# A change to a kernel

A Trainium2 kernel in Tile for eight cores. Each change is traced through the code before it is run; then its result is given, and at the end why.

## The reference

~~~python
import numpy as np
import jax
import jax.numpy as jnp
def _softmax(x, axis=-1):
    return jax.nn.softmax(x, axis=axis)
def _gelu(x):
    return jax.nn.gelu(x, approximate=True)
def _silu(x):
    return jax.nn.silu(x)
def _sigmoid(x):
    return jax.nn.sigmoid(x)
def _layernorm(x, axis=-1, eps=1e-05):
    m = jnp.mean(x, axis=axis, keepdims=True)
    v = jnp.var(x, axis=axis, keepdims=True)
    return (x - m) / jnp.sqrt(v + eps)
def _scatter_add(tgt, idx, src, axis=0):
    return tgt.at[idx].add(src)
def _segment_sum(src, seg, n):
    return jax.ops.segment_sum(src, seg, n)
kernel_name = 'mk_xattn_ffn_d1_seqx_r4_a539ad'
def setup_float32(seed: int=0):
    np.random.seed(seed)
    _w = jnp.asarray
    def _rec_inputs():
        import jax
        import jax.numpy as jnp
        _rk = jax.random.key(0)
        x = 0.0003765 + 1 * jax.random.normal(jax.random.fold_in(_rk, 1), (8, 256, 512), jnp.float32)
        _lenS = 256 - jax.random.randint(jax.random.fold_in(_rk, 7), (8,), 0, max(1, 256 // 4) + 1, jnp.int32)
        _lenS2 = 256 - jax.random.randint(jax.random.fold_in(_rk, 8), (8,), 0, max(1, 256 // 4) + 1, jnp.int32)
        _ctx_2048P = jax.random.normal(jax.random.fold_in(_rk, 11), (8, 16, 512), jnp.float32)
        _ctx_2048c = jax.random.dirichlet(jax.random.fold_in(_rk, 511), 0.3 * jnp.ones((16,), jnp.float32), (8, 256))
        _ctx_2048t = jnp.einsum('bsk,bkd->bsd', _ctx_2048c, _ctx_2048P)
        _ctx_2048t = _ctx_2048t * jax.lax.rsqrt(jnp.mean(jnp.square(_ctx_2048t)) + 1e-12) * 0.953939
        ctx_2048 = -0.000292821 + 1.00034 * (_ctx_2048t + 0.3 * jax.random.normal(jax.random.fold_in(_rk, 611), (8, 256, 512), jnp.float32))
        return (x, ctx_2048)
    x, ctx_2048 = _rec_inputs()
    def _L0_xattn_setup():
        import jax, jax.numpy as jnp
        import numpy as np
        key = jax.random.key(0)
        k1, k2, k3, k4, k5 = jax.random.split(key, 5)
        B, D_MODEL, L = (2, 256, 512)
        HEAD_DIM = 8
        H = D_MODEL // HEAD_DIM
        return {'k': jax.random.normal(k1, (B, D_MODEL, L), dtype=jnp.float32), 'v': jax.random.normal(k2, (B, D_MODEL, L), dtype=jnp.float32), 'q': jax.random.normal(k3, (B, D_MODEL, L), dtype=jnp.float32), 'ssm_kernel': jax.random.normal(k4, (H, L), dtype=jnp.float32), 'D': jax.random.normal(k5, (H,), dtype=jnp.float32), 'head_dim': HEAD_DIM}
    _L0_xattn_all = _L0_xattn_setup()
    _L0_xattn_in = {k: v for k, v in _L0_xattn_all.items() if k in ('ssm_kernel', 'D')}
    del _L0_xattn_all
    def _L0_ffn_setup():
        import jax, jax.numpy as jnp
        import numpy as np
        HIDDEN = 512
        INTER = 2048
        BATCH, LOCAL_SEQ = (2, 1024)
        key = jax.random.key(0)
        k1, k2, k3 = jax.random.split(key, 3)
        h_shard = jax.random.normal(k1, (BATCH, LOCAL_SEQ, HIDDEN), dtype=jnp.float32)
        w_gate_up = jax.random.normal(k2, (2 * INTER, HIDDEN), dtype=jnp.float32) * 0.02
        w_down = jax.random.normal(k3, (HIDDEN, INTER), dtype=jnp.float32) * 0.02
        return {'h_shard': h_shard, 'w_gate_up': w_gate_up, 'w_down': w_down}
    _L0_ffn_all = _L0_ffn_setup()
    _L0_ffn_in = {k: v for k, v in _L0_ffn_all.items() if k in ('w_gate_up', 'w_down')}
    del _L0_ffn_all
    return {'x': x, 'ctx_2048': ctx_2048, 'L0_xattn_ssm_kernel': _L0_xattn_in['ssm_kernel'], 'L0_xattn_D': _L0_xattn_in['D'], 'L0_ffn_w_gate_up': _L0_ffn_in['w_gate_up'], 'L0_ffn_w_down': _L0_ffn_in['w_down']}
def reference_float32(x, ctx_2048, L0_xattn_ssm_kernel, L0_xattn_D, L0_ffn_w_gate_up, L0_ffn_w_down):
    import jax
    import jax.numpy as jnp
    def _L0_xattn_ref(k, v, q, ssm_kernel, D, head_dim):
        import jax, jax.numpy as jnp
        import numpy as np
        B, HD, L = k.shape
        H = HD // head_dim
        fft_size = 2 * L
        k_ = k.reshape(B, H, head_dim, L)
        v_ = v.reshape(B, H, head_dim, L)
        q_ = q.reshape(B, H, head_dim, L)
        kv = jnp.einsum('bhil,bhjl->bijhl', k_, v_)
        kv_f = jnp.fft.rfft(kv, n=fft_size)
        kernel_f = jnp.fft.rfft(ssm_kernel, n=fft_size)
        y = jnp.fft.irfft(kv_f * kernel_f, n=fft_size)[..., :L]
        out = y + kv * D[None, None, None, :, None]
        out = jnp.einsum('bijhl,bhil->bjhl', out, q_)
        out = jnp.transpose(out, (0, 2, 1, 3)).reshape(B, H * head_dim, L)
        return out.astype(k.dtype)
    def _L0_ffn_ref(h_shard, w_gate_up, w_down):
        import jax, jax.numpy as jnp
        import numpy as np
        HIDDEN = 512
        INTER = 2048
        BATCH, LOCAL_SEQ = (2, 1024)
        batch, local_seq, hidden = h_shard.shape
        gate_up = jnp.einsum('bsh,oh->bso', h_shard, w_gate_up)
        gate, up = jnp.split(gate_up, 2, axis=-1)
        h = jax.nn.silu(gate) * up
        out = jnp.einsum('bsi,hi->bsh', h, w_down)
        return out
    x = x + _L0_xattn_ref(ctx_2048, ctx_2048, _layernorm(x, axis=-1), L0_xattn_ssm_kernel, L0_xattn_D, 8)
    x = x + _L0_ffn_ref(_layernorm(x, axis=-1), L0_ffn_w_gate_up, L0_ffn_w_down)
    return x
_drawn_inputs = setup_float32
def setup_float32(seed=0):
    import zlib
    import numpy as np
    out = dict(_drawn_inputs(seed))
    spreads = {}
    factors = {'L0_ffn_w_gate_up': 8.0, 'L0_ffn_w_down': 8.0}
    for name, (base, spread) in spreads.items():
        noise = np.random.default_rng([zlib.crc32(name.encode()), seed]).standard_normal(out[name].shape)
        drawn = base * np.exp(spread * noise) if base else spread * noise
        out[name] = jnp.asarray(drawn.astype(out[name].dtype))
    for name, factor in factors.items():
        out[name] = (out[name] * factor).astype(out[name].dtype)
    return out
def setup_inputs():
    return {k: jnp.asarray(v).astype(jnp.bfloat16) for k, v in setup_float32(0).items()}
def reference(**inputs):
    out = reference_float32(**{k: v.astype(jnp.float32) for k, v in inputs.items()})
    return jax.tree.map(lambda v: v.astype(jnp.bfloat16), out)
~~~

## The kernel

This version passes the check below.

~~~python
import concourse.bass as bass
from concourse import mybir
from concourse.masks import make_identity
BF16 = mybir.dt.bfloat16
F32 = mybir.dt.float32
ALU = mybir.AluOpType
ACTF = mybir.ActivationFunctionType
EPS = 1e-5
GROUPS = [list(range(8))]
def input_shard_spec():
    ax = ("core_a", "core_b", "hbm")
    return {
        "x": (None, ax, None),
        "ctx_2048": (None, ax, None),
        "L0_xattn_ssm_kernel": (ax, None),
        "L0_xattn_D": (ax,),
        "L0_ffn_w_gate_up": (ax, None),
        "L0_ffn_w_down": (None, ax),
    }
def raw(ap, offset, dims):
    return bass.AP(tensor=ap.tensor, offset=ap.offset + offset, ap=[list(ap.ap[0])] + dims)
def kernel(tc, ins, outs):
    nc = tc.nc
    out = outs[0]
    x = ins["x"][:, :, :].rearrange("(t b) q l -> t q b l", t=2)
    ctx = ins["ctx_2048"][:, :, :].rearrange("(t b) q l -> t q b l", t=2)
    sk, dd = ins["L0_xattn_ssm_kernel"], ins["L0_xattn_D"]
    wgu = ins["L0_ffn_w_gate_up"][:, :].rearrange("(c p) h -> c p h", p=128)
    wd = ins["L0_ffn_w_down"][:, :].rearrange("(c p) i -> p c i", p=128)
    with tc.sbuf_pool(name="sbuf", bufs=1) as sb, tc.psum_pool(name="psum", bufs=1) as ps, \
            tc.tile_pool(name="dram", bufs=1, space=bass.MemoryType.DRAM) as dr:
        def tile(name, shape, dt=BF16, **kw):
            return sb.tile(shape, dt, name=name, **kw)
        def bank(name, shape, dt, tag, bufs):
            return ps.tile(shape, dt, name=name, tag=tag, bufs=bufs)
        ident = tile("ident", [128, 128])
        ctx_sb = [tile(f"ctx{t}", [128, 512]) for t in range(2)]
        x_sb = [tile(f"x{t}", [128, 512]) for t in range(2)]
        wg_sb = [tile(f"wg{c}", [128, 512]) for c in range(4)]
        wd_sb = tile("wd_sb", [128, 4, 256])
        d_bc = tile("d_bc", [128, 4])
        zero = tile("zero", [128, 512])
        pad = dr.tile([4, 256], BF16, name="pad")
        toepA = tile("toepA", [128, 4, 384])
        toep0 = tile("toep0", [128, 4, 128])
        mhalf = tile("mhalf", [128, 1], F32)
        scr = tile("scr", [128, 1])
        nc.vector.memset(zero[:], 0.0)
        nc.scalar.dma_start(out=pad[:, 0:128], in_=zero[0:4, 0:128])
        nc.sync.dma_start(out=pad[:, 128:256], in_=sk[:, 0:128])
        nc.sync.dma_start(out=ctx_sb[0][:], in_=ctx[0])
        nc.sync.dma_start(out=x_sb[0][:], in_=x[0])
        ska = sk[:]
        nc.sync.dma_start(out=toepA[:], in_=bass.AP(tensor=ska.tensor, offset=ska.offset + 1,
                                                    ap=[[1, 128], [512, 4], [1, 384]]))
        nc.scalar.dma_start(out=d_bc[:], in_=bass.AP(tensor=dd[:].tensor, offset=dd[:].offset, ap=[[0, 128], [1, 4]]))
        nc.scalar.activation(scr[:], zero[:, 0:1], ACTF.Silu)
        nc.sync.dma_start(out=wg_sb[0][:], in_=wgu[0])
        pa = pad[:]
        nc.sync.dma_start(out=toep0[:], in_=bass.AP(tensor=pa.tensor, offset=pa.offset + 1,
                                                    ap=[[1, 128], [256, 4], [1, 128]]))
        nc.sync.dma_start(out=ctx_sb[1][:], in_=ctx[1])
        for c in range(1, 4):
            nc.sync.dma_start(out=wg_sb[c][:], in_=wgu[c])
        nc.sync.dma_start(out=x_sb[1][:], in_=x[1])
        nc.sync.dma_start(out=wd_sb[:], in_=wd)
        make_identity(nc, ident[:])
        nc.gpsimd.memset(mhalf[:], -0.5)
        wp = bank("wp", [128, 512], F32, "yp", 3)
        for _ in range(6):
            nc.tensor.matmul(wp[:], zero[:, 0:128], zero[:], start=True, stop=True)
        wgT = [tile(f"wgT{c}", [128, 4, 128]) for c in range(4)]
        wdT = tile("wdT", [128, 2, 512])
        wgA = [tile(f"wgA{c}", [128, 8, 512]) for c in range(4)]
        wdA = tile("wdA", [128, 8, 1024])
        cols = [(0, 0, 512), (1, 0, 256), (1, 256, 256)]
        every = [tile(f"every{k}", [128, 8, n]) for k, (_, _, n) in enumerate(cols)]
        fin = [tile(f"fin{k}", [128, n]) for k, (_, _, n) in enumerate(cols)]
        k2 = [tile(f"k2_{t}", [128, 16, 64]) for t in range(2)]
        q2 = [tile(f"q2_{t}", [128, 16, 64]) for t in range(2)]
        kv = [tile(f"kv_{t}", [128, 16, 144]) for t in range(2)]
        x2 = [tile(f"x2_{t}", [128, 512], F32) for t in range(2)]
        xnT = [tile(f"xnT_{t}", [128, 4, 128]) for t in range(2)]
        hT = [tile(f"hT_{t}", [128, 16, 128]) for t in range(2)]
        with tc.collective(replica_groups=GROUPS, sems=8,
                           shared_outs=[a[:] for a in wgA] + [wdA[:]] + [e[:] for e in every]) as cc:
            def broadcast(k, dst, src):
                inc = cc.remote_dma_broadcast_einops(dst, src, remote_sem=cc.sems[k], repeat="R p f -> S p R f")
                cc.wait_inc(cc.sems[k], inc, acquire=[dst])
            def transpose4(src):
                pt = bank("pt", [128, 4, 128], BF16, "mix", 3)
                for b in range(4):
                    nc.tensor.transpose(pt[:, b, :], src(b), ident[:])
                return pt
            def rstd(stats, tag):
                mv = tile(f"mv{tag}", [128, 2], F32)
                ve = tile(f"ve{tag}", [128, 1], F32)
                rs = tile(f"rs{tag}", [128, 1], F32)
                nc.vector.bn_aggr(out=mv[:], in_=stats)
                nc.vector.tensor_scalar(out=ve[:], in0=mv[:, 1:2], scalar1=EPS, scalar2=None, op0=ALU.add)
                nc.gpsimd.tensor_tensor(out=rs[:], in0=ve[:], in1=mhalf[:], op=ALU.pow)
                return mv, rs
            def keys(t):
                cr = tile(f"cr{t}", [128, 4, 128])
                src = raw(ctx_sb[t][:], 127, [[128, 4], [-1, 128]])
                (nc.gpsimd if t else nc.vector).tensor_copy(out=cr[:], in_=src)
                pt = transpose4(lambda b: cr[:, b, :])
                v = pt[:].rearrange("p a (h e) -> p (a h) e", h=4)
                kk = k2[t]
                nc.vector.tensor_copy(out=kk[:, :, 0:32], in_=v)
                nc.scalar.copy(out=kk[:, :, 32:48], in_=v[:, :, 0:16])
                nc.scalar.activation(kv[t][:, :, 0:32], kk[:, :, 0:32], ACTF.Square)
                for d in range(1, 5):
                    n = 32 if d < 4 else 16
                    eng = nc.gpsimd if d == 4 or (t and d == 3) else nc.vector
                    eng.tensor_mul(out=kv[t][:, :, d * 32:d * 32 + n], in0=kk[:, :, 0:n], in1=kk[:, :, d * 4:d * 4 + n])
            def queries(t):
                st = tile(f"sta{t}", [128, 6], F32)
                nc.vector.bn_stats(out=st[:], in_=x_sb[t][:])
                mv, rs = rstd(st[:], f"a{t}")
                qn = tile(f"qn{t}", [128, 512])
                nc.vector.tensor_scalar(out=qn[:], in0=x_sb[t][:], scalar1=mv[:, 0:1], scalar2=rs[:],
                                        op0=ALU.subtract, op1=ALU.mult)
                pt = transpose4(lambda b: qn[:, b * 128:(b + 1) * 128])
                v = pt[:].rearrange("p a (h e) -> p (a h) e", h=4)
                nc.scalar.copy(out=q2[t][:, :, 0:32], in_=v)
                (nc.scalar.copy if t else nc.vector.tensor_copy)(out=q2[t][:, :, 32:64], in_=v)
            def weights_gu(c):
                pt = transpose4(lambda b: wg_sb[c][:, b * 128:(b + 1) * 128])
                nc.scalar.copy(out=wgT[c][:], in_=pt[:])
                broadcast(c, wgA[c][:], wgT[c][:].rearrange("p a b -> p (a b)"))
            def weights_down():
                for i in range(2):
                    pt = transpose4(lambda b: wd_sb[:, b, i * 128:(i + 1) * 128])
                    nc.scalar.copy(out=wdT[:, i], in_=pt[:].rearrange("p a b -> p (a b)"))
                broadcast(4, wdA[:], wdT[:].rearrange("p a b -> p (a b)"))
            def conv(t, lb, ys, y4):
                for hp in range(2):
                    yp = bank("yp", [128, 2, 144], F32, "yp", 3)
                    for hh in range(2):
                        h = hp * 2 + hh
                        for s in range(lb + 1):
                            w = toep0[:, h, :] if s == lb else toepA[:, h, (lb - s - 1) * 128:(lb - s) * 128]
                            nc.tensor.matmul(yp[:, hh, :], w, kv[t][:, s * 4 + h, :], start=(s == 0), stop=(s == lb))
                    hs = slice(2 * hp, 2 * hp + 2)
                    v = yp[:, :, 0:128].rearrange("p h (d e) -> p h d e", d=4)
                    nc.scalar.copy(out=ys[:, hs, :, 16:48], in_=v)
                    nc.scalar.copy(out=ys[:, hs, 1:4, 4:16], in_=v[:, :, 1:4, 20:32])
                    nc.scalar.copy(out=y4[:, hs, :], in_=yp[:, :, 128:144])
            def mix(t, lb, acc):
                ys = tile("ys", [128, 4, 4, 48], tag="ys", bufs=3)
                y4 = tile("y4", [128, 4, 16], tag="y4", bufs=3)
                conv(t, lb, ys, y4)
                pr = tile("pr", [128, 8, 128], tag="pr", bufs=3)
                q, y, z, p = q2[t][:, lb * 4:lb * 4 + 4, :], ys[:], y4[:], pr[:]
                nc.vector.tensor_mul(out=raw(p, 0, [[128, 4], [32, 4], [1, 32]]),
                                     in0=raw(q, 32, [[-4, 4], [64, 4], [1, 32]]),
                                     in1=raw(y, 16, [[44, 4], [192, 4], [1, 32]]))
                nc.vector.tensor_mul(out=raw(p, 640, [[128, 3], [32, 4], [1, 32]]),
                                     in0=raw(q, 4, [[4, 3], [64, 4], [1, 32]]),
                                     in1=raw(y, 64, [[48, 3], [192, 4], [1, 32]]))
                nc.vector.tensor_mul(out=raw(p, 512, [[32, 4], [16, 2], [1, 16]]),
                                     in0=raw(q, 16, [[64, 4], [16, 2], [1, 16]]),
                                     in1=raw(z, 0, [[16, 4], [0, 2], [1, 16]]))
                col = (lb % 2) * 128
                for m in range(8):
                    nc.tensor.matmul(acc[:, col:col + 128], pr[:, m, :], ident[:], start=False,
                                     stop=(m == 7), skip_group_check=True)
            def attention(t, after=lambda step: None):
                st = tile(f"stb{t}", [128, 2, 6], F32)
                accs = []
                for half in range(2):
                    acc = bank("acc", [128, 256], F32, "acc", 2)
                    accs.append(acc)
                    nc.tensor.matmul(acc[:], ident[:], x_sb[t][:, half * 256:(half + 1) * 256], start=True, stop=False,
                                     skip_group_check=True)
                    for lb in (2 * half, 2 * half + 1):
                        mix(t, lb, acc)
                        after(lb)
                    nc.vector.bn_stats(out=st[:, half, :], in_=acc[:])
                mv, rs = rstd(st[:], f"b{t}")
                nm = tile(f"nm{t}", [128, 1], F32)
                nc.vector.scalar_tensor_tensor(out=nm[:], in0=mv[:, 0:1], scalar=-1.0, in1=rs[:], op0=ALU.mult, op1=ALU.mult)
                xn = tile(f"xn{t}", [128, 512])
                nc.vector.tensor_scalar(out=xn[:, 0:256], in0=accs[0][:], scalar1=mv[:, 0:1], scalar2=rs[:],
                                        op0=ALU.subtract, op1=ALU.mult)
                nc.scalar.activation(xn[:, 256:512], accs[1][:], ACTF.Identity, bias=nm[:], scale=rs[:])
                pt = transpose4(lambda b: xn[:, b * 128:(b + 1) * 128])
                nc.scalar.copy(out=xnT[t][:, 0:2], in_=pt[:, 0:2])
                nc.vector.tensor_copy(out=xnT[t][:, 2:4], in_=pt[:, 2:4])
                for half in range(2):
                    nc.scalar.copy(out=x2[t][:, half * 256:(half + 1) * 256], in_=accs[half][:])
            def gate_up(t, c, gp):
                gu = bank("gu", [128, 2, 2, 128], F32, "mix", 3)
                for j in range(2):
                    for u in range(2):
                        for hb in range(4):
                            nc.tensor.matmul(gu[:, u, j, :], wgA[c][:, 2 * gp + j + 4 * u, hb * 128:(hb + 1) * 128],
                                             xnT[t][:, hb, :], start=(hb == 0), stop=(hb == 3))
                sg = tile("sg", [128, 2, 128], tag="sg", bufs=3)
                nc.scalar.activation(sg[:], gu[:, 0], ACTF.Silu)
                s = c * 4 + gp * 2
                nc.vector.tensor_mul(out=hT[t][:, s:s + 2, :], in0=sg[:], in1=gu[:, 1])
            def down(k):
                t, lo, n = cols[k]
                dn = bank("dn", [128, n], F32, "acc", 2)
                for s in range(16):
                    ib = (s % 4) * 4 + s // 4
                    o = (ib % 2) * 512 + lo
                    nc.tensor.matmul(dn[:], hT[t][:, s, :], wdA[:, ib // 2, o:o + n], start=(s == 0), stop=(s == 15))
                nc.vector.tensor_add(out=fin[k][:], in0=dn[:], in1=x2[t][:, lo:lo + n])
                broadcast(5 + k, every[k][:], fin[k][:])
                dst = out[t * 4:t * 4 + 4, :, lo:lo + n].rearrange("b (r q) l -> q b r l", r=8)
                nc.sync.dma_start(out=dst, in_=every[k][:])
            keys(0)
            queries(0)
            dI = tile("dI", [128, 4, 128])
            d_f = tile("d_f", [128, 4], F32)
            nc.gpsimd.tensor_copy(out=d_f[:], in_=d_bc[:])
            flip = raw(ident[:], 127, [[-1, 128]])
            for h in range(4):
                nc.gpsimd.tensor_scalar(out=dI[:, h, :], in0=flip, scalar1=d_f[:, h:h + 1], scalar2=None, op0=ALU.mult)
            nc.vector.tensor_add(out=toep0[:], in0=toep0[:], in1=dI[:])
            weights_gu(0)
            attention(0)
            for c in range(1, 4):
                weights_gu(c)
            weights_down()
            keys(1)
            queries(1)
            order = [(c, gp) for c in range(4) for gp in range(2)]
            it = iter(order)
            def filler(lb):
                for _ in range(2):
                    gate_up(0, *next(it))
            attention(1, filler)
            for c, gp in it:
                gate_up(0, c, gp)
            down(0)
            for c, gp in order:
                gate_up(1, c, gp)
            down(1)
            down(2)
~~~

## The check

Each version is built for the chip and then run in the instruction-level simulator with its race detector on. The run must end, and the outputs must be finite and agree with the reference within bounds. A version can fail by a data race, a semaphore race, a deadlock, NaN or inf, wrong values, a read of memory that it has not written, or a refusal by the build. The simulator fills memory that was never written with NaN and refuses most reads of bytes that still belong to an earlier tile. Tile gives a tile its slot at its first write; tiles of one tag take their slots in the order in which the code first writes them, while other ready work may be reordered; a deadlock over slots is found when the kernel is built.

## Change 1, to the kernel above

~~~diff
--- before.py
+++ after.py
@@ -27,7 +27,8 @@
     sk, dd = ins["L0_xattn_ssm_kernel"], ins["L0_xattn_D"]
     wgu = ins["L0_ffn_w_gate_up"][:, :].rearrange("(c p) h -> c p h", p=128)
     wd = ins["L0_ffn_w_down"][:, :].rearrange("(c p) i -> p c i", p=128)
-    with tc.sbuf_pool(name="sbuf", bufs=1) as sb, tc.psum_pool(name="psum", bufs=1) as ps, \
+    E = mybir.EngineType
+    with tc.manual_schedule(engines={E.PE, E.Activation, E.DVE, E.Pool, E.SP}), tc.sbuf_pool(name="sbuf", bufs=1) as sb, tc.psum_pool(name="psum", bufs=1) as ps, \
             tc.tile_pool(name="dram", bufs=1, space=bass.MemoryType.DRAM) as dr:
         def tile(name, shape, dt=BF16, **kw):
             return sb.tile(shape, dt, name=name, **kw)
@@ -45,27 +46,30 @@
         toep0 = tile("toep0", [128, 4, 128])
         mhalf = tile("mhalf", [128, 1], F32)
         scr = tile("scr", [128, 1])
+        z4 = tile("z4", [4, 128])
+        nc.vector.memset(z4[:], 0.0)
         nc.vector.memset(zero[:], 0.0)
-        nc.scalar.dma_start(out=pad[:, 0:128], in_=zero[0:4, 0:128])
+        nc.scalar.dma_start(out=pad[:, 0:128], in_=z4[:])
+        nc.sync.dma_start(out=ctx_sb[0][:], in_=ctx[0])
         nc.sync.dma_start(out=pad[:, 128:256], in_=sk[:, 0:128])
-        nc.sync.dma_start(out=ctx_sb[0][:], in_=ctx[0])
         nc.sync.dma_start(out=x_sb[0][:], in_=x[0])
         ska = sk[:]
         nc.sync.dma_start(out=toepA[:], in_=bass.AP(tensor=ska.tensor, offset=ska.offset + 1,
                                                     ap=[[1, 128], [512, 4], [1, 384]]))
-        nc.scalar.dma_start(out=d_bc[:], in_=bass.AP(tensor=dd[:].tensor, offset=dd[:].offset, ap=[[0, 128], [1, 4]]))
-        nc.scalar.activation(scr[:], zero[:, 0:1], ACTF.Silu)
         nc.sync.dma_start(out=wg_sb[0][:], in_=wgu[0])
         pa = pad[:]
         nc.sync.dma_start(out=toep0[:], in_=bass.AP(tensor=pa.tensor, offset=pa.offset + 1,
                                                     ap=[[1, 128], [256, 4], [1, 128]]))
         nc.sync.dma_start(out=ctx_sb[1][:], in_=ctx[1])
-        for c in range(1, 4):
+        nc.sync.dma_start(out=wg_sb[1][:], in_=wgu[1])
+        nc.sync.dma_start(out=x_sb[1][:], in_=x[1])
+        for c in range(2, 4):
             nc.sync.dma_start(out=wg_sb[c][:], in_=wgu[c])
-        nc.sync.dma_start(out=x_sb[1][:], in_=x[1])
         nc.sync.dma_start(out=wd_sb[:], in_=wd)
+        nc.scalar.activation(scr[:], zero[:, 0:1], ACTF.Silu)
         make_identity(nc, ident[:])
         nc.gpsimd.memset(mhalf[:], -0.5)
+        nc.gpsimd.dma_start(out=d_bc[:], in_=bass.AP(tensor=dd[:].tensor, offset=dd[:].offset, ap=[[0, 128], [1, 4]]))
         wp = bank("wp", [128, 512], F32, "yp", 3)
         for _ in range(6):
             nc.tensor.matmul(wp[:], zero[:, 0:128], zero[:], start=True, stop=True)
@@ -100,107 +104,138 @@
                 nc.vector.tensor_scalar(out=ve[:], in0=mv[:, 1:2], scalar1=EPS, scalar2=None, op0=ALU.add)
                 nc.gpsimd.tensor_tensor(out=rs[:], in0=ve[:], in1=mhalf[:], op=ALU.pow)
                 return mv, rs
-            def keys(t):
-                cr = tile(f"cr{t}", [128, 4, 128])
-                src = raw(ctx_sb[t][:], 127, [[128, 4], [-1, 128]])
-                (nc.gpsimd if t else nc.vector).tensor_copy(out=cr[:], in_=src)
-                pt = transpose4(lambda b: cr[:, b, :])
-                v = pt[:].rearrange("p a (h e) -> p (a h) e", h=4)
-                kk = k2[t]
-                nc.vector.tensor_copy(out=kk[:, :, 0:32], in_=v)
-                nc.scalar.copy(out=kk[:, :, 32:48], in_=v[:, :, 0:16])
-                nc.scalar.activation(kv[t][:, :, 0:32], kk[:, :, 0:32], ACTF.Square)
-                for d in range(1, 5):
-                    n = 32 if d < 4 else 16
-                    eng = nc.gpsimd if d == 4 or (t and d == 3) else nc.vector
-                    eng.tensor_mul(out=kv[t][:, :, d * 32:d * 32 + n], in0=kk[:, :, 0:n], in1=kk[:, :, d * 4:d * 4 + n])
-            def queries(t):
+            V, A, G = nc.vector, nc.scalar, nc.gpsimd
+            S = {}
+            def k_rev(t, eng):
+                S["cr", t] = tile(f"cr{t}", [128, 4, 128])
+                eng.tensor_copy(out=S["cr", t][:], in_=raw(ctx_sb[t][:], 127, [[128, 4], [-1, 128]]))
+            def k_tr(t):
+                pt = transpose4(lambda b: S["cr", t][:, b, :])
+                S["k", t] = pt[:].rearrange("p a (h e) -> p (a h) e", h=4)
+            def k_main(t):
+                V.tensor_copy(out=k2[t][:, :, 0:32], in_=S["k", t])
+            def k_dup(t):
+                A.copy(out=k2[t][:, :, 32:48], in_=S["k", t][:, :, 0:16])
+            def k_sq(t):
+                A.activation(kv[t][:, :, 0:32], k2[t][:, :, 0:32], ACTF.Square)
+            def k_mul(t, d, eng):
+                n = 32 if d < 4 else 16
+                eng.tensor_mul(out=kv[t][:, :, d * 32:d * 32 + n], in0=k2[t][:, :, 0:n], in1=k2[t][:, :, d * 4:d * 4 + n])
+            def q_stats(t):
                 st = tile(f"sta{t}", [128, 6], F32)
-                nc.vector.bn_stats(out=st[:], in_=x_sb[t][:])
-                mv, rs = rstd(st[:], f"a{t}")
-                qn = tile(f"qn{t}", [128, 512])
-                nc.vector.tensor_scalar(out=qn[:], in0=x_sb[t][:], scalar1=mv[:, 0:1], scalar2=rs[:],
-                                        op0=ALU.subtract, op1=ALU.mult)
-                pt = transpose4(lambda b: qn[:, b * 128:(b + 1) * 128])
-                v = pt[:].rearrange("p a (h e) -> p (a h) e", h=4)
-                nc.scalar.copy(out=q2[t][:, :, 0:32], in_=v)
-                (nc.scalar.copy if t else nc.vector.tensor_copy)(out=q2[t][:, :, 32:64], in_=v)
-            def weights_gu(c):
-                pt = transpose4(lambda b: wg_sb[c][:, b * 128:(b + 1) * 128])
-                nc.scalar.copy(out=wgT[c][:], in_=pt[:])
+                V.bn_stats(out=st[:], in_=x_sb[t][:])
+                S["q", t] = rstd(st[:], f"a{t}")
+            def q_norm(t):
+                mv, rs = S["q", t]
+                S["qn", t] = tile(f"qn{t}", [128, 512])
+                V.tensor_scalar(out=S["qn", t][:], in0=x_sb[t][:], scalar1=mv[:, 0:1], scalar2=rs[:],
+                                op0=ALU.subtract, op1=ALU.mult)
+            def q_tr(t):
+                pt = transpose4(lambda b: S["qn", t][:, b * 128:(b + 1) * 128])
+                S["qt", t] = pt[:].rearrange("p a (h e) -> p (a h) e", h=4)
+            def q_copy(t, half, copy):
+                copy(out=q2[t][:, :, half * 32:half * 32 + 32], in_=S["qt", t])
+            def w_tr(c):
+                S["w", c] = transpose4(lambda b: wg_sb[c][:, b * 128:(b + 1) * 128])
+            def w_send(c):
+                A.copy(out=wgT[c][:], in_=S["w", c][:])
                 broadcast(c, wgA[c][:], wgT[c][:].rearrange("p a b -> p (a b)"))
-            def weights_down():
-                for i in range(2):
-                    pt = transpose4(lambda b: wd_sb[:, b, i * 128:(i + 1) * 128])
-                    nc.scalar.copy(out=wdT[:, i], in_=pt[:].rearrange("p a b -> p (a b)"))
+            def wd_tr(i):
+                S["wd", i] = transpose4(lambda b: wd_sb[:, b, i * 128:(i + 1) * 128])
+            def wd_copy(i):
+                A.copy(out=wdT[:, i], in_=S["wd", i][:].rearrange("p a b -> p (a b)"))
+            def wd_send():
                 broadcast(4, wdA[:], wdT[:].rearrange("p a b -> p (a b)"))
-            def conv(t, lb, ys, y4):
+            def toep_diag():
+                dI = tile("dI", [128, 4, 128])
+                d3 = raw(d_bc[:], 0, [[1, 4], [0, 128]])
+                V.tensor_mul(out=dI[:], in0=raw(ident[:], 127, [[0, 4], [-1, 128]]), in1=d3)
+                S["dI"] = dI
+            def toep_add():
+                V.tensor_add(out=toep0[:], in0=toep0[:], in1=S["dI"][:])
+            def conv(t, lb, part):
+                if part != 1:
+                    S["yp", t, lb] = []
                 for hp in range(2):
-                    yp = bank("yp", [128, 2, 144], F32, "yp", 3)
+                    if part != 1:
+                        S["yp", t, lb].append(bank("yp", [128, 2, 144], F32, "yp", 3))
+                    yp = S["yp", t, lb][hp]
                     for hh in range(2):
                         h = hp * 2 + hh
                         for s in range(lb + 1):
+                            if (s == lb and part == 0) or (s < lb and part == 1):
+                                continue
                             w = toep0[:, h, :] if s == lb else toepA[:, h, (lb - s - 1) * 128:(lb - s) * 128]
-                            nc.tensor.matmul(yp[:, hh, :], w, kv[t][:, s * 4 + h, :], start=(s == 0), stop=(s == lb))
+                            nc.tensor.matmul(yp[:, hh, :], w, kv[t][:, s * 4 + h, :], start=(s == 0), stop=(s == lb),
+                                             skip_group_check=True)
+            def evac(t, lb):
+                ys = tile("ys", [128, 4, 4, 48], tag="ys", bufs=3)
+                y4 = tile("y4", [128, 4, 16], tag="y4", bufs=3)
+                S["y", t, lb] = ys, y4
+                for hp in range(2):
+                    yp = S["yp", t, lb][hp]
                     hs = slice(2 * hp, 2 * hp + 2)
                     v = yp[:, :, 0:128].rearrange("p h (d e) -> p h d e", d=4)
-                    nc.scalar.copy(out=ys[:, hs, :, 16:48], in_=v)
-                    nc.scalar.copy(out=ys[:, hs, 1:4, 4:16], in_=v[:, :, 1:4, 20:32])
-                    nc.scalar.copy(out=y4[:, hs, :], in_=yp[:, :, 128:144])
-            def mix(t, lb, acc):
-                ys = tile("ys", [128, 4, 4, 48], tag="ys", bufs=3)
-                y4 = tile("y4", [128, 4, 16], tag="y4", bufs=3)
-                conv(t, lb, ys, y4)
+                    A.copy(out=ys[:, hs, :, 16:48], in_=v)
+                    A.copy(out=ys[:, hs, 1:4, 4:16], in_=v[:, :, 1:4, 20:32])
+                    A.copy(out=y4[:, hs, :], in_=yp[:, :, 128:144])
+            def prod(t, lb):
+                ys, y4 = S["y", t, lb]
                 pr = tile("pr", [128, 8, 128], tag="pr", bufs=3)
+                S["pr", t, lb] = pr
                 q, y, z, p = q2[t][:, lb * 4:lb * 4 + 4, :], ys[:], y4[:], pr[:]
-                nc.vector.tensor_mul(out=raw(p, 0, [[128, 4], [32, 4], [1, 32]]),
-                                     in0=raw(q, 32, [[-4, 4], [64, 4], [1, 32]]),
-                                     in1=raw(y, 16, [[44, 4], [192, 4], [1, 32]]))
-                nc.vector.tensor_mul(out=raw(p, 640, [[128, 3], [32, 4], [1, 32]]),
-                                     in0=raw(q, 4, [[4, 3], [64, 4], [1, 32]]),
-                                     in1=raw(y, 64, [[48, 3], [192, 4], [1, 32]]))
-                nc.vector.tensor_mul(out=raw(p, 512, [[32, 4], [16, 2], [1, 16]]),
-                                     in0=raw(q, 16, [[64, 4], [16, 2], [1, 16]]),
-                                     in1=raw(z, 0, [[16, 4], [0, 2], [1, 16]]))
-                col = (lb % 2) * 128
+                V.tensor_mul(out=raw(p, 0, [[128, 4], [32, 4], [1, 32]]),
+                             in0=raw(q, 32, [[-4, 4], [64, 4], [1, 32]]),
+                             in1=raw(y, 16, [[44, 4], [192, 4], [1, 32]]))
+                V.tensor_mul(out=raw(p, 640, [[128, 3], [32, 4], [1, 32]]),
+                             in0=raw(q, 4, [[4, 3], [64, 4], [1, 32]]),
+                             in1=raw(y, 64, [[48, 3], [192, 4], [1, 32]]))
+                V.tensor_mul(out=raw(p, 512, [[32, 4], [16, 2], [1, 16]]),
+                             in0=raw(q, 16, [[64, 4], [16, 2], [1, 16]]),
+                             in1=raw(z, 0, [[16, 4], [0, 2], [1, 16]]))
+            def acc_x(t, half):
+                S["acc", t, half] = bank("acc", [128, 256], F32, "acc", 2)
+                nc.tensor.matmul(S["acc", t, half][:], ident[:], x_sb[t][:, half * 256:(half + 1) * 256],
+                                 start=True, stop=False, skip_group_check=True)
+            def red(t, lb):
+                acc, col = S["acc", t, lb // 2], (lb % 2) * 128
                 for m in range(8):
-                    nc.tensor.matmul(acc[:, col:col + 128], pr[:, m, :], ident[:], start=False,
+                    nc.tensor.matmul(acc[:, col:col + 128], S["pr", t, lb][:, m, :], ident[:], start=False,
                                      stop=(m == 7), skip_group_check=True)
-            def attention(t, after=lambda step: None):
-                st = tile(f"stb{t}", [128, 2, 6], F32)
-                accs = []
+            def n_stats(t, half):
+                if ("st", t) not in S:
+                    S["st", t] = tile(f"stb{t}", [128, 2, 6], F32)
+                V.bn_stats(out=S["st", t][:, half, :], in_=S["acc", t, half][:])
+            def n_rstd(t):
+                S["n", t] = rstd(S["st", t][:], f"b{t}")
+            def n_norm(t):
+                mv, rs = S["n", t]
+                nm = tile(f"nm{t}", [128, 1], F32)
+                xn = tile(f"xn{t}", [128, 512])
+                S["xn", t] = xn
+                V.scalar_tensor_tensor(out=nm[:], in0=mv[:, 0:1], scalar=-1.0, in1=rs[:], op0=ALU.mult, op1=ALU.mult)
+                A.activation(xn[:, 256:512], S["acc", t, 1][:], ACTF.Identity, bias=nm[:], scale=rs[:])
+                V.tensor_scalar(out=xn[:, 0:256], in0=S["acc", t, 0][:], scalar1=mv[:, 0:1], scalar2=rs[:],
+                                op0=ALU.subtract, op1=ALU.mult)
+            def n_tr(t):
+                pt = transpose4(lambda b: S["xn", t][:, b * 128:(b + 1) * 128])
+                A.copy(out=xnT[t][:, 0:2], in_=pt[:, 0:2])
+                V.tensor_copy(out=xnT[t][:, 2:4], in_=pt[:, 2:4])
+            def n_keep(t):
                 for half in range(2):
-                    acc = bank("acc", [128, 256], F32, "acc", 2)
-                    accs.append(acc)
-                    nc.tensor.matmul(acc[:], ident[:], x_sb[t][:, half * 256:(half + 1) * 256], start=True, stop=False,
-                                     skip_group_check=True)
-                    for lb in (2 * half, 2 * half + 1):
-                        mix(t, lb, acc)
-                        after(lb)
-                    nc.vector.bn_stats(out=st[:, half, :], in_=acc[:])
-                mv, rs = rstd(st[:], f"b{t}")
-                nm = tile(f"nm{t}", [128, 1], F32)
-                nc.vector.scalar_tensor_tensor(out=nm[:], in0=mv[:, 0:1], scalar=-1.0, in1=rs[:], op0=ALU.mult, op1=ALU.mult)
-                xn = tile(f"xn{t}", [128, 512])
-                nc.vector.tensor_scalar(out=xn[:, 0:256], in0=accs[0][:], scalar1=mv[:, 0:1], scalar2=rs[:],
-                                        op0=ALU.subtract, op1=ALU.mult)
-                nc.scalar.activation(xn[:, 256:512], accs[1][:], ACTF.Identity, bias=nm[:], scale=rs[:])
-                pt = transpose4(lambda b: xn[:, b * 128:(b + 1) * 128])
-                nc.scalar.copy(out=xnT[t][:, 0:2], in_=pt[:, 0:2])
-                nc.vector.tensor_copy(out=xnT[t][:, 2:4], in_=pt[:, 2:4])
-                for half in range(2):
-                    nc.scalar.copy(out=x2[t][:, half * 256:(half + 1) * 256], in_=accs[half][:])
-            def gate_up(t, c, gp):
+                    A.copy(out=x2[t][:, half * 256:(half + 1) * 256], in_=S["acc", t, half][:])
+            def gate_up(t, g):
+                c, gp = g // 2, g % 2
                 gu = bank("gu", [128, 2, 2, 128], F32, "mix", 3)
-                for j in range(2):
-                    for u in range(2):
+                for u in range(2):
+                    for j in range(2):
                         for hb in range(4):
                             nc.tensor.matmul(gu[:, u, j, :], wgA[c][:, 2 * gp + j + 4 * u, hb * 128:(hb + 1) * 128],
                                              xnT[t][:, hb, :], start=(hb == 0), stop=(hb == 3))
                 sg = tile("sg", [128, 2, 128], tag="sg", bufs=3)
-                nc.scalar.activation(sg[:], gu[:, 0], ACTF.Silu)
+                A.activation(sg[:], gu[:, 0], ACTF.Silu)
                 s = c * 4 + gp * 2
-                nc.vector.tensor_mul(out=hT[t][:, s:s + 2, :], in0=sg[:], in1=gu[:, 1])
+                V.tensor_mul(out=hT[t][:, s:s + 2, :], in0=sg[:], in1=gu[:, 1])
             def down(k):
                 t, lo, n = cols[k]
                 dn = bank("dn", [128, n], F32, "acc", 2)
@@ -208,36 +243,112 @@
                     ib = (s % 4) * 4 + s // 4
                     o = (ib % 2) * 512 + lo
                     nc.tensor.matmul(dn[:], hT[t][:, s, :], wdA[:, ib // 2, o:o + n], start=(s == 0), stop=(s == 15))
-                nc.vector.tensor_add(out=fin[k][:], in0=dn[:], in1=x2[t][:, lo:lo + n])
+                V.tensor_add(out=fin[k][:], in0=dn[:], in1=x2[t][:, lo:lo + n])
                 broadcast(5 + k, every[k][:], fin[k][:])
                 dst = out[t * 4:t * 4 + 4, :, lo:lo + n].rearrange("b (r q) l -> q b r l", r=8)
                 nc.sync.dma_start(out=dst, in_=every[k][:])
-            keys(0)
-            queries(0)
-            dI = tile("dI", [128, 4, 128])
-            d_f = tile("d_f", [128, 4], F32)
-            nc.gpsimd.tensor_copy(out=d_f[:], in_=d_bc[:])
-            flip = raw(ident[:], 127, [[-1, 128]])
-            for h in range(4):
-                nc.gpsimd.tensor_scalar(out=dI[:, h, :], in0=flip, scalar1=d_f[:, h:h + 1], scalar2=None, op0=ALU.mult)
-            nc.vector.tensor_add(out=toep0[:], in0=toep0[:], in1=dI[:])
-            weights_gu(0)
-            attention(0)
-            for c in range(1, 4):
-                weights_gu(c)
-            weights_down()
-            keys(1)
-            queries(1)
-            order = [(c, gp) for c in range(4) for gp in range(2)]
-            it = iter(order)
-            def filler(lb):
-                for _ in range(2):
-                    gate_up(0, *next(it))
-            attention(1, filler)
-            for c, gp in it:
-                gate_up(0, c, gp)
+            k_rev(0, V)
+            k_tr(0)
+            k_main(0)
+            k_dup(0)
+            k_sq(0)
+            k_mul(0, 4, G)
+            q_stats(0)
+            k_mul(0, 1, V)
+            toep_diag()
+            k_mul(0, 2, V)
+            k_mul(0, 3, V)
+            w_tr(0)
+            conv(0, 3, 0)
+            q_norm(0)
+            w_send(0)
+            toep_add()
+            q_tr(0)
+            conv(0, 3, 1)
+            q_copy(0, 0, V.tensor_copy)
+            q_copy(0, 1, V.tensor_copy)
+            acc_x(0, 1)
+            acc_x(0, 0)
+            k_rev(1, G)
+            evac(0, 3)
+            conv(0, 2, 2)
+            prod(0, 3)
+            evac(0, 2)
+            k_tr(1)
+            conv(0, 1, 2)
+            red(0, 3)
+            k_main(1)
+            prod(0, 2)
+            evac(0, 1)
+            conv(0, 0, 2)
+            red(0, 2)
+            prod(0, 1)
+            k_mul(1, 4, G)
+            n_stats(0, 1)
+            evac(0, 0)
+            k_dup(1)
+            red(0, 1)
+            w_tr(1)
+            w_send(1)
+            prod(0, 0)
+            k_sq(1)
+            red(0, 0)
+            k_mul(1, 1, V)
+            n_stats(0, 0)
+            n_rstd(0)
+            k_mul(1, 3, G)
+            k_mul(1, 2, V)
+            q_stats(1)
+            n_norm(0)
+            w_tr(2)
+            n_tr(0)
+            n_keep(0)
+            w_send(2)
+            gate_up(0, 0)
+            w_tr(3)
+            w_send(3)
+            gate_up(0, 1)
+            conv(1, 3, 2)
+            evac(1, 3)
+            q_norm(1)
+            q_tr(1)
+            q_copy(1, 0, A.copy)
+            q_copy(1, 1, A.copy)
+            acc_x(1, 1)
+            acc_x(1, 0)
+            gate_up(0, 2)
+            prod(1, 3)
+            conv(1, 2, 2)
+            evac(1, 2)
+            gate_up(0, 3)
+            prod(1, 2)
+            conv(1, 1, 2)
+            evac(1, 1)
+            red(1, 3)
+            gate_up(0, 4)
+            prod(1, 1)
+            conv(1, 0, 2)
+            evac(1, 0)
+            red(1, 2)
+            n_stats(1, 1)
+            gate_up(0, 5)
+            prod(1, 0)
+            red(1, 1)
+            red(1, 0)
+            n_stats(1, 0)
+            n_rstd(1)
+            wd_tr(0)
+            wd_copy(0)
+            wd_tr(1)
+            wd_copy(1)
+            wd_send()
+            gate_up(0, 6)
+            n_norm(1)
+            gate_up(0, 7)
+            n_tr(1)
+            n_keep(1)
             down(0)
-            for c, gp in order:
-                gate_up(1, c, gp)
+            for g in range(8):
+                gate_up(1, g)
             down(1)
             down(2)
~~~

### Trace

1. Hunks in order.
 - `tc.manual_schedule(engines={...})` is entered: each of the five engines now follows the written order.
 - Loads: new `z4` [4,128] feeds `pad[:, 0:128]`. `d_bc` moves to the gpsimd queue. `ctx`, `wg`, `x` loads are permuted, and the Silu warm-up moves later.
 - `keys`/`queries`/`weights_*`/`attention` are cut into `k_*`, `q_*`, `w_*`, `n_*` pieces that pass tiles through the dict `S`. Tags: `mix` (3), `yp` (3), `acc` (2), `ys`/`y4`/`pr` (3 each).
 - `toep_diag` replaces four gpsimd multiplies with one vector multiply; `d_f` is gone.
 - `conv` gains `part` 0/1/2 and `skip_group_check=True`. `mix` becomes `evac`, `prod`, `red`.
 - `gate_up` swaps its `u` and `j` loops.
 - A flat list of calls replaces the driver, with blocks of t=0 and t=1 taken in the order 3, 2, 1, 0.

2. Loads. Does any read of `pad` or `d_bc` precede its writer? `nc.vector.memset(z4[:], 0.0)` writes all of `z4` before the scalar DMA reads it. Both halves of `pad` are written above the `toep0` load, which reads offsets up to 1+127+127 = 255 within each 256-element row. `d_bc` is written above `toep_diag()`. All producers precede their readers under the same names, and Tile makes the semaphores.

3. `toep_diag`: `raw(ident[:], 127, [[0, 4], [-1, 128]])` reads 127..0 four times, and `raw(d_bc[:], 0, [[1, 4], [0, 128]])` reads d 0..3, each 128 times. The output is [128,4,128], all in SBUF, on the vector engine. `ident` comes from `make_identity` earlier. Shapes agree, and `toep_add()` stands before `conv(0, 3, 1)`, the first reader of the corrected `toep0`.

4. Keys. Does a product read part of `k2` before it is written? d=1..3 read columns up to 12+32 = 44, so they need `k_dup` (32:48). For t=0, `k_dup(0)` precedes all of them. For t=1, `k_mul(1, 4, G)` stands before `k_dup(1)`, but reads only 0:16 and 16:32, from `k_main(1)`. `k_mul(1, 1, V)`, `(1,3,G)`, `(1,2,V)` follow `k_dup(1)`. All of `kv[1]` is written before `conv(1, 3, 2)`.

5. Slots of `mix`. Order: k_tr(0)→0, w_tr(0)→1, q_tr(0)→2, k_tr(1)→0, w_tr(1)→1, w_tr(2)→2, n_tr(0)→0, gu0→1, w_tr(3)→0, gu1→2, q_tr(1)→1.
 - k_tr(1) needs `k_main(0)`, `k_dup(0)`: earlier on their queues.
 - w_tr(2) needs both `q_copy(0)`: earlier.
 - n_tr(0) needs `k_main(1)`, `k_dup(1)`: earlier.
 - w_tr(3) needs the two copies of `n_tr(0)`: earlier; gu1 needs `w_send(2)`, whose scalar copy stands after `n_keep(0)`, and that needs only finished accumulators.
 - q_tr(1) needs gu0's Silu and multiply: earlier.
 No tenant waits on an instruction written after it, so no cycle forms here.

6. Slots of `yp`: wp→0, lb3→1,2, lb2→0,1, lb1→2,0, lb0→1,2, then t=1 lb3→0,1. The second lb2 tile needs `evac(0, 3)`, which needs `conv(0, 3, 1)`; that call is above `conv(0, 2, 2)` on TensorE. The lb1 tiles need `evac(0, 3)` and `evac(0, 2)`, both written above. `ys`: `evac(0, 0)` needs `prod(0, 3)`, above. `pr`: `prod(0, 0)` needs `red(0, 3)`, above. `acc`: t=1 halves follow `n_keep(0)`, and `down(0)` follows `n_keep(1)`. PSUM is 3+3+2 = 8 banks, as before. Slots close.

7. Broadcasts. `broadcast` sends and then waits for the same k. Can one core's wait hold up another's send? Every core runs the same list, each send precedes its wait, and send k depends on nothing a later send delivers. `gate_up(0, 6)` uses chunk 3, sent by `w_send(3)` above. No cycle is visible.

8. `conv` in two parts. The call `conv(0, 3, 0)` runs, per `hp`, one tile `[128, 2, 144]` F32: 2·144·4 = 1152 bytes, one bank.
 - hp=0, hh=0 (h=0): s=0 with start=True, s=1 and s=2 with start=False, into `yp[:, 0, :]`, columns 0..143. s=3 is skipped by `s == lb and part == 0`.
 - hp=0, hh=1 (h=1): s=0 with `start=(s == 0)` True, into columns 144..287 of the same bank, then s=1, s=2.
 - hp=1: the same for h=2 and h=3 in another bank.
 Does the second start touch the first group, which is still open? The Trainium skill's page PSUM — Partial Sum Buffer states that a first matmul clears the written bits over the entire 2 KiB bank in the quadrants it writes, not only over its own columns, leaving the data. All 128 partitions are written, so all four quadrants are cleared. After h=1's s=0, the bits of columns 0..143 are clear while the data of h=0's three blocks still stands.

9. Then `conv(0, 3, 1)`: hh=0, s=3, `start=(s == 0)` is False, weight `toep0[:, 0, :]`, into `yp[:, 0, :]`. The bits are clear, so the same page's rule is overwrite: the sum over s=0..2 is lost, and only the s=3 term remains. hh=1, s=3: the bits of columns 144..287 were set by its own matmuls and nothing cleared them since, so it accumulates properly. Heads 0 and 2 of block 3 for t=0 are therefore wrong, heads 1 and 3 right. Does anything between the parts restore the bits? `q_tr(0)` writes a `mix` bank and no call there writes the `yp` banks. `skip_group_check=True` on these matmuls leaves the overlap of open groups to pass without that check.

10. Do the other calls share this? With part 2, h=0 runs s=0..lb to its end before h=1 starts; the clear then hits a finished group whose data stays. `gate_up` likewise finishes each four-matmul group. `acc` has one start over all 256 columns per bank, and `red` only accumulates. Only `conv(0, 3, ...)` is split.

11. Size of the loss. For output positions 384..511 the dropped terms are the Toeplitz blocks for s=0,1,2, hundreds of products of unit-scale kernel entries with `kv`, against at most 128 retained terms. `evac(0, 3)` copies the truncated sums, `prod` and `red` fold them into columns of `acc`, and layernorm and the FFN spread them over each row of t=0. Everything remains finite and every byte read was written.

12. Remaining pieces. `n_rstd` follows both `n_stats` of its t. `evac` writes ys columns 16:48 for d=0 and 4:48 for d=1..3; `prod` reads from 16, 12, 8, 4 for the diagonal walk, all covered. `red(0, 3)` follows `acc_x(0, 1)`.

13. Weighing: ordering, slots and legality close on the printed lines. The open group cut by the neighbour's start in `conv(0, 3, 0)` happens on every schedule, since TensorE runs matmuls in program order. The forecast is finite but wrong values in the outputs.

Verdict before the run: it gives wrong values (chance of passing: 4 in 100).

### Result

The version gave wrong values.

~~~text
AssertionError: relative error 3.822352e-01 > 2e-2
assert 0.382235172324699 < 0.02
~~~

## Trying a fix

Steps 8 and 9 found it: the relative error 3.822352e-01 against 2e-2 follows from `conv(0, 3, 0)`, where head 1's `start` clears the bits of open head 0 in the same `yp` bank, and head 3's those of head 2. The repair needs one start per bank.

~~~diff
--- before.py
+++ after.py
@@ -161,4 +161,7 @@
                         S["yp", t, lb].append(bank("yp", [128, 2, 144], F32, "yp", 3))
                     yp = S["yp", t, lb][hp]
+                    if part == 0:
+                        nc.tensor.matmul(yp[:].rearrange("p a b -> p (a b)"), zero[:, 0:128], zero[:, 0:288],
+                                         start=True, stop=False, skip_group_check=True)
                     for hh in range(2):
                         h = hp * 2 + hh
@@ -167,5 +170,5 @@
                                 continue
                             w = toep0[:, h, :] if s == lb else toepA[:, h, (lb - s - 1) * 128:(lb - s) * 128]
-                            nc.tensor.matmul(yp[:, hh, :], w, kv[t][:, s * 4 + h, :], start=(s == 0), stop=(s == lb),
+                            nc.tensor.matmul(yp[:, hh, :], w, kv[t][:, s * 4 + h, :], start=(s == 0 and part != 0), stop=(s == lb),
                                              skip_group_check=True)
             def evac(t, lb):
~~~

In the split call, one zero matmul starts each bank over all 288 columns and sets their bits, as `acc_x` does for `acc`. Every head's later matmul then adds, also in part 1, and the unsplit calls keep their starts. The tile is still 1152 bytes and no slot is added. The small risks are the flattened output pattern and a further wrong value behind this one; neither is visible in the printed lines. Chance of passing: 93 in 100.

The patched version passed the check.

The run confirms that the split `conv(0, 3, ...)` was the only fault the check met; the patched version was not run on a chip. The patch cures the fault: the sums of s=0..2 now stand when s=3 is added. It keeps the split and the written order, and gives up only a little TensorE work, two zero matmuls. No other call splits its groups, so no other place needs mending.

## Why change 1 failed

The rule that decides is on the Trainium skill's page PSUM — Partial Sum Buffer: a matmul with start clears the written bits of its whole 2 KiB bank in the quadrants it writes, not the data, and a later matmul without start overwrites where the bit is clear.

In the kernel before the change the same `start=(s == 0)` stood, protected because each head ran through s=lb before the next head of its bank began.

A chip would be harmed: the page reports this as measured on trn2, with no error raised.

The trace in hindsight. The forecast of wrong values was right. Steps 8 and 9 decided it, by the true cause, and step 10 rightly limits it to the split call.

Step 7 is false at "sends and then waits for the same k" and "each send precedes its wait": `cc.wait_inc` as written executes nothing and holds no engine; it declares the count, and later reads and writes of `dst` on this core wait. Its finding of no cycle stands.

Step 11 is false at "over each row of t=0". Each head owns 32 of a tile's 128 rows, and layernorm and the FFN work within a row, so only the 64 rows of heads 0 and 2 on each core are spoilt.

The slot walk of step 6 recounts correctly. The pass of the patched version settles the doubts on slots, broadcasts, `k2` and the new loads in the simulator.

To carry over. When a change splits accumulation groups that share a PSUM bank and quadrants into parts, list the start flags in issue order and check that no start falls while a neighbouring group has begun and still has a matmul to come. A `skip_group_check=True` added beside the split is a reason to make that list.
